# A change to a kernel

A Trainium2 kernel in raw Bass. Each change is traced through the code before it is run; then its result is given, and at the end why.

## The inputs

From the reference program:

~~~python
kernel_name = 'mk_vit_tower_cls_d1_tok_img1024_r4_9d7a92'
~~~

The reference program's inputs, by name, type and shape:

~~~text
x: float32 [64, 96, 96, 3]
cls_tok: float32 [1, 1, 256]
L0_tok_W_proj: float32 [256, 768]
L0_tok_b_proj: float32 [256]
L0_tok_pos_emb: float32 [36, 256]
L0_attn_W_qkv: float32 [256, 768]
L0_attn_b_qkv: float32 [768]
L0_attn_W_out: float32 [256, 256]
L0_attn_b_out: float32 [256]
L0_ffn_w1: float32 [1024, 256]
L0_ffn_conv_w: float32 [1024, 1, 3]
L0_ffn_conv_b: float32 [1024]
L0_ffn_w2: float32 [256, 1024]
~~~

## The kernel

This version passes the check below. Parts that the changes do not touch are left out, as marked.

~~~python
from contextlib import ExitStack
import numpy as np
import concourse.bass as bass
from concourse import mybir
F32 = mybir.dt.float32
BF16 = mybir.dt.bfloat16
ALU = mybir.AluOpType
ACT = mybir.ActivationFunctionType
AX = mybir.AxisListType
IMAGES, SIDE, CHANNELS = 64, 96, 3
PATCH = 16
GRID = SIDE // PATCH
TOKENS = GRID * GRID + 1
E = 256
HEADS = 16
DH = E // HEADS
HIDDEN = 1024
PATCH_DIM = PATCH * PATCH * CHANNELS
STRIP = PATCH * CHANNELS
# ... lines 20 to 25 stand in the diff
GROUPS = IMAGES // GI
GT = GI * TOKENS
HALF = GT // 2
HI = GI // 2
TILES = -(-GT // P)
ROWS = [min(P, GT - t * P) for t in range(TILES)]
BAND = GI * GRID
PC = PATCH_DIM // P
EC = E // P
HC = HIDDEN // P
PAIRS = GI // 2
SPAN = 64 + TOKENS
HH = HEADS // 2
TRI = 3
TK = TRI * TOKENS
NTRI = -(-HEADS // TRI)
DV = DH + 1
PITCH = TOKENS + 1
BANK = 512
# ... lines 45 to 78 stand in the diff
    ctx = ExitStack()
    with ctx:
        def sb(name, shape, dt=F32):
            return ctx.enter_context(nc.sbuf_tensor(name, shape, dt))
        def sem(name):
            return ctx.enter_context(nc.semaphore(name))
        cst = sb("cst", [P, C_ALL])
        ident, ones = cst[:, C_ID:C_ID + P], cst[:, C_ONE:C_ONE + P]
        identb = sb("identb", [P, P], BF16)
        wpT = sb("wpT", [P, PC, E])
        wqkv = sb("wqkv", [P, EC, 3 * E])
        wout = sb("wout", [P, EC, E])
        t1 = sb("t1", [P, EC, HIDDEN], BF16)
        t2 = sb("t2", [P, HC, E], BF16)
        bqk = sb("bqk", [P, 4])
        bv = sb("bv", [P, E])
        bo = sb("bo", [P, E])
        cw = sb("cw", [P, HC, 3])
        cb = sb("cb", [P, HC])
        table = sb("table", [P, TILES, E])
        wstat = sb("wstat", [P, 12])
        xr = sb("xr", [BAND, GRID, PATCH_DIM])
        patT = sb("patT", [P, PC, GT])
        h0 = sb("h0", [P, TILES, E])
# ... lines 103 to 116 stand in the diff
        PTW = NTRI * SPAN
        pT = region[:, 3 * GT:3 * GT + 2 * PTW].rearrange("p (s j q) -> p s j q", s=2, j=NTRI)
        o_tok = region[:, 3 * GT + 2 * PTW:3 * GT + 2 * PTW + 2 * E].rearrange("p (s e) -> p s e", s=2)
        assert 3 * GT + 2 * PTW + 2 * E <= HC * GT
        mxb = sb("mxb", [P, 2, HEADS])
        recb = sb("recb", [P, 2, HEADS])
        oT = xlnT
        h1 = sb("h1", [P, TILES, E])
        st2 = sb("st2", [P, TILES, 6])
# ... lines 126 to 131 stand in the diff
        rbc = sb("rbc", [P, GT])
        hs = sb("hs", [P, 2, GI * PITCH + 2])
        acc = sb("acc", [P, 3, GT])
        amax = sb("amax", [P, GT])
# ... lines 136 to 147 stand in the diff
        held = sem("held")
        vscr = nc.dram_tensor("vscr", [GT, E], F32).ap()
        tscr = nc.dram_tensor("tscr", [GT, E], F32).ap()
        S = {name: sem(name) for name in PER_GROUP}
        def upto(name, g, n=None):
            k = PER_GROUP[name]
            return g * k + (k if n is None else n) + CREDIT.get(name, 0)
        ld_cst, ld_wp, ld_w, ld_small, ld_tab, ld_w12 = (sem(n) for n in (
            "ld_cst", "ld_wp", "ld_w", "ld_small", "ld_tab", "ld_w12"))
        tab_sum, tab_stored, tab_loaded, tab_zero = (sem(n) for n in ("tab_sum", "tab_stored", "tab_loaded", "tab_zero"))
# ... lines 158 to 164 stand in the diff
        for s in range(PAIRS + 3):
            MID += [(k, s - d) for k, d in (("scores", 0), ("turn_probs", 1), ("values", 2), ("turn_out", 3))
# ... lines 167 to 180 stand in the diff
                if 0 <= c - 1 < HC:
                    order.append(("conv", c - 1))
                if 0 <= c - 2 < HC:
# ... lines 184 to 196 stand in the diff
                    if name in steps:
                        steps[name](g + 1 if name in FRONT_STEPS else g, i)
            play(FRONT0, -1)
            if "setup_end" in steps:
                steps["setup_end"]()
# ... lines 202 to 210 stand in the diff
            def load_x(g):
                for wp in range(GRID):
                    sp.dma_start(xr[:, wp, :].rearrange("p (i k) -> p i k", i=PATCH), x_v[g, wp])\
                        .then_inc(S["x_loaded"], 16)
            sp.dma_start(wp_raw, w_proj.rearrange("(m p) k -> p m k", p=P)).then_inc(ld_wp, 16)
            load_x(0)
            sp.dma_start(wqkv[:, :, :], w_qkv.rearrange("(m p) n -> p m n", p=P)).then_inc(ld_w, 16)
            sp.dma_start(wout[:, :, :], w_out.rearrange("(m p) n -> p m n", p=P)).then_inc(ld_w, 16)
            sp.dma_start(w1_raw.rearrange("p (c k) -> p c k", c=HC), w1.rearrange("(c p) k -> p c k", p=P))\
# ... lines 220 to 246 stand in the diff
        @block.gpsimd
# ... lines 248 to 265 stand in the diff
            def norm1(g, t):
# ... lines 267 to 307 stand in the diff
            act.dma_start(pt37[0:1, 0, :], cls_tok.rearrange("a b e -> (a b) e")).then_inc(ld_tab, 16)
            act.dma_start(pt37[1:TOKENS, 0, :], pos).then_inc(ld_tab, 16)
            act.dma_start(pt37[1:TOKENS, 1, :],
                          b_proj.rearrange("(a e) -> a e", a=1).to_broadcast([TOKENS - 1, E])).then_inc(ld_tab, 16)
            act.dma_start(bqk[:, :], b_qkv[0:2 * E].rearrange("(m p) -> p m", p=P),
                          allow_slow_non_contiguous=True).then_inc(ld_small, 16)
            act.dma_start(bv[:, :], b_qkv[2 * E:3 * E].rearrange("(a e) -> a e", a=1).to_broadcast([P, E]))\
                .then_inc(ld_small, 16)
            act.dma_start(bo[:, :], b_out.rearrange("(a e) -> a e", a=1).to_broadcast([P, E])).then_inc(ld_small, 16)
            act.dma_start(cw[:, :, :], conv_w.rearrange("(c p) a k -> p c (a k)", p=P)).then_inc(ld_small, 16)
            act.dma_start(cb[:, :], conv_b.rearrange("(c p) -> p c", p=P), allow_slow_non_contiguous=True).then_inc(ld_small, 32)
            act.wait_ge(tab_sum, 1)
            act.dma_start(tscr.rearrange("(b n) e -> n b e", n=TOKENS),
                          pt37[:, 0:1, :].to_broadcast([TOKENS, GI, E])).then_inc(tab_stored, 16)
# ... lines 322 to 325 left out
            act.dma_start(table[0:ROWS[-1], TILES - 1, :], tscr[full:GT]).then_inc(tab_loaded, 16)
            for k in range(3):
                act.wait_ge(wpt_filled, k + 1)
# ... lines 329 to 346 stand in the diff
                               bank(4 + t % 2)[:, 0:2 * P].rearrange("p (m q) -> p m q", m=2)[:, :, 0:r], ACT.Copy)\
                    .then_inc(S["xnt_evac"], 1)
            def qk(g, i):
                n, m = QK[i]
                act.wait_ge(S["qk_filled"], upto("qk_filled", g, i + 1))
                dst = qT if m < 2 else kT
                act.activation(dst[:, m % 2, n * HALF:(n + 1) * HALF], bank(4 + i % 2)[:, 0:HALF], ACT.Identity,
                               bias=bqk[:, m:m + 1]).then_inc(S["qk_evac"], 1)
            def scores(g, p):
                act.wait_ge(S["sub"], upto("sub", g, p + 1))
                act.activation(probs[0:SPAN, p % 3], probs[0:SPAN, p % 3], ACT.Exp).then_inc(S["probs"], 1)
            def turn_probs(g, p):
                act.wait_ge(S["pt_filled"], upto("pt_filled", g, p + 1))
                if p >= 2:
                    act.wait_ge(S["av_filled"], upto("av_filled", g, p - 1))
                act.activation(pT[0:TK, p % 2].rearrange("p (a j) q -> p a j q", a=2),
                               bank(4, 2)[0:TK].rearrange("p (a c) -> p a c", a=2)[:, :, 0:3 * SPAN]
                               .rearrange("p a (j q) -> p a j q", j=3), ACT.Copy).then_inc(S["pt_evac"], 1)
# ... lines 365 to 382 left out
            def turn_quant(g, t):
                r = ROWS[t]
                act.wait_ge(S["q1t_filled"], upto("q1t_filled", g, t + 1))
                act.activation(q1T[:, :, t * P:t * P + r],
                               bank(6 + t % 2)[:, 0:P].bitcast(BF16).rearrange("p (m q) -> p m q", m=2)[:, :, 0:r],
                               ACT.Copy).then_inc(S["q1t_evac"], 1)
# ... lines 389 to 394 left out
            def row_scale1(g, t):
                row_scale(g, t, "rb_filled", small2[:, 5, :], "dg1")
            def rbc_copy(g, _):
                act.wait_ge(S["rb_filled"], upto("rb_filled", g))
                act.activation(rbc[:, :], bank(4, 2)[:, 0:GT], ACT.Copy).then_inc(S["rbc"], 1)
            def hidden(g, c):
# ... lines 401 to 403 left out
                act.activation(acc[:, c % 3].rearrange("p (b n) -> p b n", b=GI), taps(c, 1), ACT.Identity,
# ... lines 405 to 408 left out
                act.wait_ge(S["u"], upto("u", g, c + 1))
                act.activation(acc[:, c % 3], u[:, c], ACT.Abs).then_inc(S["mag"], 1)
            def row_scale2(g, t):
# ... lines 412 to 418 stand in the diff
        def _(pe):
            def transpose(dst, src):
                n = src.shape[0]
                idt = ident if src.dtype == F32 else identb
                return pe.transpose(dst, src, idt[0:n, 0:n])
            pe.wait_ge(ld_cst, 16)
            pe.wait_ge(ld_wp, 16)
            for k in range(3):
                for a in range(2):
                    for m in range(EC):
# ... lines 429 to 431 left out
                ins.then_inc(wpt_filled, 1)
            def pixels(g, f):
# ... lines 434 to 436 left out
                if f >= 2:
                    pe.wait_ge(S["xt_evac"], upto("xt_evac", g, f - 1))
                for k in range(3):
                    ins = transpose(bank(4 + f % 2)[:, k * BAND:(k + 1) * BAND],
                                    xr[:, 3 * w + k, c * P:(c + 1) * P])
                ins.then_inc(S["xt_filled"], 1)
            def patch(g, t):
                if t == 0:
                    pe.wait_ge(wpt_ready, 3)
                    pe.wait_ge(S["xt_evac"], upto("xt_evac", g))
                if t >= 2:
                    pe.wait_ge(S["h0_added"], upto("h0_added", g, t - 1))
                r = ROWS[t]
                for c in range(PC):
# ... lines 451 to 463 stand in the diff
                if i == 0:
                    pe.wait_ge(ld_w, 32)
                    pe.wait_ge(S["xnt_evac"], upto("xnt_evac", g))
                if i >= 2:
                    pe.wait_ge(S["qk_evac"], upto("qk_evac", g, i - 1))
                for k in range(EC):
                    ins = pe.matmul(bank(4 + i % 2)[:, 0:HALF], wqkv[:, k, m * P:(m + 1) * P],
                                    xlnT[:, k, n * HALF:(n + 1) * HALF], start=(k == 0), stop=(k == EC - 1))
                ins.then_inc(S["qk_filled"], 1)
            def vals(g, t):
                r = ROWS[t]
                if t == 0:
                    pe.wait_ge(S["h0_added"], upto("h0_added", g))
                if t >= 2:
                    pe.wait_ge(S["v_ready"], upto("v_ready", g, t - 1))
                for k in range(EC):
                    ins = pe.matmul(bank(6 + t % 2)[0:r, 0:E], xlnT[:, k, t * P:t * P + r], wqkv[:, k, 2 * E:3 * E],
                                    start=(k == 0), stop=(k == EC - 1))
                ins.then_inc(S["v_filled"], 1)
            def sbank(p):
                return 2 * ((p + 1) % 2)
# ... lines 485 to 492 stand in the diff
                    pe.wait_ge(S["sub"], upto("sub", g, p - 1))
                for m in range(EC):
                    for i in range(2):
                        img = 2 * p + i
                        w = 64 if i == 0 else TOKENS
                        ins = pe.matmul(bank(sbank(p) + m)[64 * i:64 * i + w, 0:HALF],
                                        qT[:, m, img * TOKENS:img * TOKENS + w],
                                        kb[:, m, img].rearrange("p h k -> p (h k)"), start=True, stop=True)
                ins.then_inc(S["s_filled"], 1)
            def turn_probs(g, p):
                pe.wait_ge(S["probs"], upto("probs", g, p + 1))
                if p >= 1:
                    pe.wait_ge(S["pt_evac"], upto("pt_evac", g, p))
                flat = probs[:, p % 3].rearrange("p h k -> p (h k)")
                for j in range(NTRI):
                    a = triple_start(j) * TOKENS
                    ins = transpose(bank(4 + j // 3)[0:TK, (j % 3) * SPAN:(j % 3 + 1) * SPAN], flat[0:SPAN, a:a + TK])
# ... lines 510 to 517 stand in the diff
                for j in range(NTRI):
                    h, n = TRI * j, min(TRI, HEADS - TRI * j)
                    for i in range(2):
# ... lines 521 to 527 stand in the diff
                pe.wait_ge(S["o_ready"], upto("o_ready", g, p + 1))
                if p >= 1:
                    pe.wait_ge(S["ot_evac"], upto("ot_evac", g, p))
                for m in range(EC):
                    ins = transpose(bank(7)[:, m * P:m * P + SPAN], o_tok[0:SPAN, p % 2, m * P:(m + 1) * P])
                ins.then_inc(S["ot_filled"], 1)
            def project(g, t):
                r = ROWS[t]
                if t == 0:
                    pe.wait_ge(S["ot_evac"], upto("ot_evac", g))
                    pe.wait_ge(S["sub"], upto("sub", g))
                if t >= 4:
                    pe.wait_ge(S["h1"], upto("h1", g, t - 3))
# ... lines 541 to 558 left out
            def row_scale1(g, t):
                row_scale(g, t, 4, "dg1", "rb_filled")
            def hidden(g, c):
                if c == 0:
                    pe.wait_ge(S["q1t_evac"], upto("q1t_evac", g))
                    pe.wait_ge(S["h1"], upto("h1", g))
                if c >= 2:
                    pe.wait_ge(S["hs"], upto("hs", g, c - 1))
                for n in range(2):
                    for k in range(EC):
                        ins = pe.matmul(bank(2 * (c % 2) + n)[:, 0:HALF], t1[:, k, c * P:(c + 1) * P],
                                        q1T[:, k, n * HALF:(n + 1) * HALF], start=(k == 0), stop=(k == EC - 1))
                ins.then_inc(S["g_filled"], 1)
            def turn_max(g, _):
                pe.wait_ge(S["amax"], upto("amax", g))
                for t in range(TILES):
                    ins = transpose(bank(0, 2)[0:ROWS[t], t * P:(t + 1) * P], amax[:, t * P:t * P + ROWS[t]])
# ... lines 576 to 590 stand in the diff
                pe.matmul(bank(0)[:, 0:2], ones, wstat[:, 0:2], start=True, stop=True).then_inc(w_tot, 1)
                pe.wait_ge(tern, 2)
                pe.wait_ge(identb_ready, 1)
                for m in range(EC):
                    for c in range(HC):
                        ins = transpose(bank(1 + m).bitcast(BF16)[:, c * P:(c + 1) * P],
                                        tern1[:, c * E + m * P:c * E + (m + 1) * P])
                    ins.then_inc(ternT_filled, 1)
                for half in range(2):
                    if half == 1:
                        pe.wait_ge(w_step, 3)
                    for c in range(HC // 2):
                        for m in range(EC):
                            ins = transpose(bank([3, 0][half]).bitcast(BF16)[:, (2 * c + m) * P:(2 * c + m + 1) * P],
# ... lines 605 to 625 stand in the diff
                    dve.wait_ge(tab_loaded, 32)
                dve.wait_ge(S["patch_filled"], upto("patch_filled", g, t + 1))
                dve.tensor_tensor(h0[0:r, t, :], bank(6 + t % 2)[0:r, 0:E], table[0:r, t, :], ALU.add)\
                    .then_inc(S["h0_added"], 1)
                dve.wait_ge(S["h0_added"], upto("h0_added", g, t + 1))
                dve.bn_stats(st1[0:r, t, :], h0[0:r, t, :]).then_inc(S["stats1"], 1)
                dve.wait_ge(S["stats1"], upto("stats1", g, t + 1))
                dve.sem_inc(held, 1)
                dve.bn_aggr(mv1[0:r, t, :], st1[0:r, t, :]).then_inc(S["mv1"], 1)
            def norm1(g, t):
# ... lines 636 to 651 stand in the diff
                    .rearrange("p m (h k) -> p m h k", h=HH)
            def scores(g, p):
                dve.wait_ge(S["s_filled"], upto("s_filled", g, p + 1))
                mx = mxb[0:SPAN, p % 2, :].rearrange("p (m h) -> p m h", m=2)
                dve.tensor_reduce(mx, sview(p), AX.X, ALU.max).then_inc(S["mx"], 1)
                dve.wait_ge(S["mx"], upto("mx", g, p + 1))
                if p >= 3:
                    dve.wait_ge(S["pt_filled"], upto("pt_filled", g, p - 2))
                dst = probs[0:SPAN, p % 3].rearrange("p (m h) k -> p m h k", m=2)
                dve.tensor_tensor(dst, sview(p), mx.unsqueeze(3).to_broadcast([SPAN, 2, HH, TOKENS]),
                                  ALU.subtract).then_inc(S["sub"], 1)
            def values(g, p):
                dve.wait_ge(S["av_filled"], upto("av_filled", g, p + 1))
                av = bank(6)[0:SPAN, 0:HEADS * DV].rearrange("p (h d) -> p h d", d=DV)
                dve.reciprocal(recb[0:SPAN, p % 2, :], av[:, :, DH]).then_inc(S["rec"], 1)
                dve.wait_ge(S["rec"], upto("rec", g, p + 1))
                if p >= 2:
                    dve.wait_ge(S["ot_filled"], upto("ot_filled", g, p - 1))
                dve.tensor_tensor(o_tok[0:SPAN, p % 2].rearrange("p (h d) -> p h d", d=DH), av[:, :, 0:DH],
                                  recb[0:SPAN, p % 2, :].unsqueeze(2).to_broadcast([SPAN, HEADS, DH]), ALU.mult)\
                    .then_inc(S["o_ready"], 1)
            def project(g, t):
# ... lines 674 to 676 left out
                if t == 0:
                    dve.wait_ge(S["out_stored"], upto("out_stored", g, 0))
                dve.tensor_tensor(h1[0:r, t, :], bank(t % 4)[0:r, 0:E], h0[0:r, t, :], ALU.add)\
                    .then_inc(S["h1"], 1)
                dve.wait_ge(S["h1"], upto("h1", g, t + 1))
                dve.bn_stats(st2[0:r, t, :], h1[0:r, t, :]).then_inc(S["stats2"], 1)
                dve.wait_ge(S["stats2"], upto("stats2", g, t + 1))
                dve.sem_inc(held, 1)
                dve.bn_aggr(mv2[0:r, t, :], st2[0:r, t, :]).then_inc(S["mv2"], 1)
            def norm2(g, t):
                r = ROWS[t]
                if t == 0:
                    dve.wait_ge(S["rstd2"], upto("rstd2", g))
                dve.tensor_scalar(xn2[0:r, t, :], h1[0:r, t, :], mv2[0:r, t, 0:1], small2[0:r, 1, t:t + 1],
                                  ALU.subtract, ALU.mult).then_inc(S["xn2"], 1)
                dve.wait_ge(S["xn2"], upto("xn2", g, t + 1))
                dve.tensor_reduce(small2[0:r, 2, t:t + 1], xn2[0:r, t, :], AX.X, ALU.max,
                                  apply_absolute_value=True).then_inc(S["am2"], 1)
            def quant_scales(g, sm, top, a, names, wcol):
# ... lines 696 to 702 left out
                dve.tensor_scalar(sm[:, a + 2, :], sm[:, a + 4, :], QUANT_MAX, None, ALU.mult).then_inc(S[sc], 1)
# ... lines 704 to 713 left out
            def hidden(g, c):
# ... lines 715 to 721 left out
                dst = taps(c, 1).rearrange("p (n b) k -> p n b k", n=2)
                dve.tensor_tensor(dst, src, rbc[:, :].rearrange("p (n b k) -> p n b k", n=2, b=HI), ALU.mult)\
                    .then_inc(S["hs"], 1)
            def conv(g, c):
                a = acc[:, c % 3].rearrange("p (b n) -> p b n", b=GI)
                dve.wait_ge(S["acc0"], upto("acc0", g, c + 1))
                dve.scalar_tensor_tensor(out=a, in0=taps(c, 0), scalar=cw[:, c, 0:1], in1=a,
                                         op0=ALU.mult, op1=ALU.add).then_inc(S["acc1"], 1)
                dve.wait_ge(S["acc1"], upto("acc1", g, c + 1))
                dve.scalar_tensor_tensor(out=a, in0=taps(c, 2), scalar=cw[:, c, 2:3], in1=a,
                                         op0=ALU.mult, op1=ALU.add).then_inc(S["acc2"], 1)
# ... lines 733 to 738 left out
            def scale2(g, _):
# ... lines 740 to 749 left out
                dve.reciprocal(small3[:, 2, :], small3[:, 1, :]).then_inc(S["inv2"], 1)
# ... lines 751 to 753 left out
                dve.tensor_scalar(small3[:, 2, :], small3[:, 2, :], QUANT_MAX, None, ALU.mult)\
                    .then_inc(S["sc2"], 1)
            def quant2(g, c):
                if c == 0:
                    dve.wait_ge(S["sb_filled"], upto("sb_filled", g))
                dve.tensor_tensor(u[:, c], u[:, c], bank(2, 2)[:, 0:GT], ALU.mult).then_inc(S["us"], 1)
                if c >= 1:
                    round2(g, c - 1)
                if c == HC - 1:
                    round2(g, c)
# ... lines 764 to 775 stand in the diff
                        .then_inc(w_abs, 1)
                dve.wait_ge(w_tot, 1)
                dve.tensor_scalar(wstat[:, 4:6], bank(0)[:, 0:2], 1.0 / (HIDDEN * E), QUANT_EPS,
                                  ALU.mult, ALU.max).then_inc(w_step, 1)
# ... lines 780 to 783 left out
                for k, (raw, t) in enumerate(((w1_raw, tern1), (w2_raw, tern2))):
                    dve.tensor_scalar(raw, raw, wstat[:, 6 + k:7 + k], ROUND, ALU.mult, ALU.add)\
                        .then_inc(w_step, 1)
                    n += 1
                    dve.wait_ge(w_step, n)
# ... lines 789 to 794 stand in the diff
                    dve.tensor_copy(t1[:, m, :], bank(1 + m).bitcast(BF16)).then_inc(ternT_ready, 1)
                for half in range(2):
                    dve.wait_ge(ternT_filled, 3 + half)
                    dve.tensor_copy(t2[:, 4 * half:4 * half + 4, :].rearrange("p c e -> p (c e)"),
# ... lines 799 to 805 stand in the diff
    import concourse.bacc as _bacc
    from concourse.bass_utils import run_bass_kernel_spmd as _run
# ... lines 808 to 813 left out
    args.append(nc.dram_tensor("out_0_dram", (IMAGES, TOKENS, E), F32, kind="ExternalOutput").ap())
# ... lines 815 to 817 left out
~~~

## The check

Each version is built for the chip and then run in the instruction-level simulator with its race detector on. The run must end, and the outputs must be finite and agree with the reference within bounds. A version can fail by a data race, a semaphore race, a deadlock, NaN or inf, wrong values, a read of memory that it has not written, or a refusal by the build. The simulator fills memory that was never written with NaN and refuses most reads of bytes that still belong to an earlier tile.

## Change 1, to the kernel above

~~~diff
--- before.py
+++ after.py
@@ -20,6 +20,7 @@
 LN_EPS = 1e-5
 QUANT_EPS = 1e-5
 QUANT_MAX = 127.0
+ATTN_SCALE = E ** -0.5
 ROUND = 12582912.0
 P = 128
 GI = 16
@@ -45,34 +46,29 @@
 XFILLS = 2 * PC
 QFILLS = 8
 C_ID, C_ONE = 0, P
-C_MASK = 2 * P
-C_VM = C_MASK + HH
-C_ALL = C_VM + HEADS * DV
+C_SUM = 2 * P
+C_ALL = C_SUM + HEADS
 def triple_start(j):
     return min(TRI * j, HEADS - TRI)
+def slot(h):
+    return h - triple_start(h // TRI)
 def constants():
     c = np.zeros((P, C_ALL), np.float32)
     c[:, C_ID:C_ID + P] = np.eye(P)
     c[:, C_ONE:C_ONE + P] = 1.0
-    for p in range(P):
-        c[p, C_MASK + p // DH] = 1.0
     for h in range(HEADS):
-        block = h // TRI
-        slot = h - triple_start(block)
-        rows = slice(slot * TOKENS, (slot + 1) * TOKENS)
-        c[rows, C_VM + h * DV:C_VM + h * DV + DH] = 1.0 / DH
-        c[rows, C_VM + h * DV + DH] = 1.0
+        c[slot(h) * TOKENS:(slot(h) + 1) * TOKENS, C_SUM + h] = 1.0
     return c
 PER_GROUP = dict(
     x_loaded=16 * GRID, xt_filled=XFILLS, xt_evac=XFILLS, patch_filled=TILES, h0_added=TILES,
     stats1=TILES, mv1=TILES, var1=1, rstd1=1, xn1=TILES, h0b=TILES, xnt_filled=TILES, xnt_evac=TILES,
-    qk_filled=QFILLS, qk_evac=QFILLS, kb=2, v_filled=TILES, v_ready=TILES, v_stored=32, vrep=16 * TRI,
-    s_filled=PAIRS, mx=PAIRS, sub=PAIRS, probs=PAIRS, pt_filled=PAIRS, pt_evac=PAIRS, vblk=PAIRS,
+    qk_filled=QFILLS, qk_evac=QFILLS, kb0=16 * HEADS, kb1=16 * HEADS, v_filled=TILES, v_ready=TILES, v_stored=32, vblk=16 * HEADS,
+    s_filled=PAIRS, mx=PAIRS, sub=PAIRS, probs=PAIRS, pt_filled=PAIRS, pt_evac=PAIRS,
     av_filled=PAIRS, rec=PAIRS, o_ready=PAIRS, ot_filled=PAIRS, ot_evac=PAIRS,
     op_filled=TILES, h1=TILES, stats2=TILES, mv2=TILES, var2=1, rstd2=1, xn2=TILES, am2=TILES,
     clip1=1, inv1=1, sc1=1, q1s=TILES, q1=TILES, q1t_filled=TILES, q1t_evac=TILES, dg1=TILES, rb_filled=TILES,
     rbc=1, g_filled=HC, hs=HC, acc0=HC, acc1=HC, acc2=HC, u=HC, mag=HC, amax=HC, amt_filled=1, am3=2, clip2=1, inv2=1,
-    sc2=1, dg2=TILES, sb_filled=TILES, us=HC, q2=HC, y_filled=TILES, out_ready=TILES, out_stored=16 * TILES,
+    sc2=1, dg2=TILES, sb_filled=TILES, us=HC, q2=HC, y_filled=HC, out_ready=TILES, out_stored=16 * TILES,
 )
 CREDIT = dict(out_ready=1, out_stored=1)
 def build(nc, x, cls_tok, w_proj, b_proj, pos, w_qkv, b_qkv, w_out, b_out, w1, conv_w, conv_b, w2, consts, out):
@@ -103,14 +99,12 @@
         st1 = sb("st1", [P, TILES, 6])
         mv1 = sb("mv1", [P, TILES, 2])
         small1 = sb("small1", [P, 3, TILES])
-        xn1 = sb("xn1", [P, 2, E])
         xlnT = sb("xlnT", [P, EC, GT])
         qT = sb("qT", [P, EC, GT])
         kT = sb("kT", [P, EC, GT])
         kb = sb("kb", [P, EC, GI, HH, TOKENS])
         v = sb("v", [P, TILES, E])
-        vrep = sb("vrep", [TK, GI, E])
-        vblk = sb("vblk", [TK, 2, 2, HEADS, DV])
+        vblk = sb("vblk", [TK, GI, HEADS, DV])
         region = sb("region", [P, HC * GT])
         u = region[:, :].rearrange("p (c n) -> p c n", c=HC)
         probs = region[:, 0:3 * GT].rearrange("p (s h k) -> p s h k", s=3, h=HEADS)
@@ -126,6 +120,7 @@
         mv2 = sb("mv2", [P, TILES, 2])
         small2 = sb("small2", [P, 7, TILES])
         xn2 = sb("xn2", [P, TILES, E])
+        xn1 = xn2
         q1 = sb("q1", [P, 2, E], BF16)
         q1T = sb("q1T", [P, EC, GT], BF16)
         diag = sb("diag", [P, 2, P])
@@ -136,12 +131,12 @@
         small3 = sb("small3", [P, 4, TILES])
         q2 = sb("q2", [P, HC, GT], BF16)
         pt37 = xn2[0:TOKENS, 0:2, :]
-        wp_raw = kb[:, 0, :, :, :].rearrange("p a b c -> p (a b c)")[:, 0:2 * PATCH_DIM]\
-            .rearrange("p (m k) -> p m k", m=2)
+        q2_flat = q2[:, :, :].rearrange("p c n -> p (c n)")
+        wp_raw = q2_flat.bitcast(F32)[:, 0:2 * PATCH_DIM].rearrange("p (m k) -> p m k", m=2)
         w1_raw = region[:, 0:HC * E]
         w2_raw = region[:, HC * E:2 * HC * E]
-        tern1 = q2[:, :, :].rearrange("p c n -> p (c n)")[:, 0:HC * E]
-        tern2 = q2[:, :, :].rearrange("p c n -> p (c n)")[:, HC * E:2 * HC * E]
+        tern1 = q2_flat[:, 0:HC * E]
+        tern2 = q2_flat[:, HC * E:2 * HC * E]
         ps = ctx.enter_context(nc.psum_tensor("ps", [P, 8 * BANK], F32))
         def bank(b, n=1):
             return ps[:, b * BANK:(b + n) * BANK]
@@ -158,7 +153,7 @@
         cleared, wpt_filled, wpt_ready = sem("cleared"), sem("wpt_filled"), sem("wpt_ready")
         w_abs, w_tot, w_step, tern, ternT_filled, ternT_ready = (sem(n) for n in (
             "w_abs", "w_tot", "w_step", "tern", "ternT_filled", "ternT_ready"))
-        identb_ready, vones = sem("identb_ready"), sem("vones")
+        identb_ready, vones, bv_scaled = sem("identb_ready"), sem("vones"), sem("bv_scaled")
         x_v = x.rearrange("(g b) (hp i) (wp j) c -> g wp (b hp) i (j c)", b=GI, i=PATCH, j=PATCH)
         out_v = out.rearrange("(g b) n e -> g (b n) e", b=GI)
         MID = []
@@ -167,14 +162,14 @@
                     if 0 <= s - d < PAIRS]
         MID += [("project", t) for t in range(TILES)]
         def back_order(with_front):
-            f = [("pixels", i) for i in range(XFILLS)] + [("patch", 0), ("patch", 1)]
-            order = [("rstd2", 0)] + (f if with_front else [])
+            first = [("pixels", i) for i in range(XFILLS)] + [("patch", 0), ("patch", 1)]
+            front = {0: [("patch", 2)], 1: [("patch", 3)], 2: [("patch", 4), ("rstd1", 0)],
+                     3: [("norm1", t) for t in range(TILES)], 4: [("turn1", t) for t in range(TILES)],
+                     5: [("qk", 0), ("qk", 1)], 6: [("qk", 2), ("qk", 3)], 7: [("qk", 4), ("qk", 5)],
+                     8: [("qk", 6), ("qk", 7)]}
+            order = [("rstd2", 0)] + (first if with_front else [])
             order += [("norm2", t) for t in range(TILES)] + [("scale1", 0)]
             order += [("quant1", t) for t in range(TILES)] + [("row_scale1", t) for t in range(TILES)] + [("rbc", 0)]
-            front = {1: [("patch", 2)], 2: [("patch", 3)], 3: [("patch", 4), ("rstd1", 0)],
-                     4: [("norm1", t) for t in range(TILES)],
-                     5: [("qk", i) for i in range(0, 4)], 6: [("qk", i) for i in range(4, 8)],
-                     7: [("vals", t) for t in range(TILES)]}
             for c in range(HC + 2):
                 if c < HC:
                     order.append(("hidden", c))
@@ -184,13 +179,20 @@
                     order.append(("absmax", c - 2))
                 if with_front:
                     order += front.get(c, [])
-            order += [("turn_max", 0), ("scale2", 0)] + [("row_scale2", t) for t in range(TILES)]
-            order += [("quant2", c) for c in range(HC)] + [("down", t) for t in range(TILES)]
+            order += [("turn_max", 0), ("scale2", 0)]
+            if with_front:
+                order += [("vals", t) for t in range(3)]
+            order += [("row_scale2", t) for t in range(TILES)]
+            if with_front:
+                order += [("vals", t) for t in range(3, TILES)]
+            order += [("quant2", c) for c in range(HC)] + [("down", c) for c in range(HC)]
+            order += [("result", t) for t in range(TILES)]
             return order
         FRONT0 = [("pixels", i) for i in range(XFILLS)] + [("patch", t) for t in range(TILES)] + [("rstd1", 0)]\
-            + [("norm1", t) for t in range(TILES)] + [("qk", i) for i in range(QFILLS)]\
+            + [("norm1", t) for t in range(TILES)] + [("turn1", t) for t in range(TILES)]\
+            + [("qk", i) for i in range(QFILLS)]\
             + [("vals", t) for t in range(TILES)]
-        FRONT_STEPS = {"pixels", "patch", "rstd1", "norm1", "qk", "vals"}
+        FRONT_STEPS = {"pixels", "patch", "rstd1", "norm1", "turn1", "qk", "vals"}
         def run(engine, steps):
             def play(order, g):
                 for name, i in order:
@@ -202,9 +204,11 @@
             with engine.Fori(0, GROUPS - 1) as g:
                 play(MID + back_order(True), g)
             play(MID + back_order(False), GROUPS - 1)
-        QK = [(n, m) for n in range(2) for m in (2, 3, 0, 1)]
+        QK = [(n, m) for m0 in (2, 0) for n in range(2) for m in (m0, m0 + 1)]
         def taps(c, k):
             return hs[:, c % 2, k:k + GI * PITCH].rearrange("p (b n) -> p b n", b=GI)[:, :, 0:TOKENS]
+        def down_at(t):
+            return bank([0, 1, 6][t // 2])[:, (t % 2) * E:(t % 2 + 1) * E]
         block = ctx.enter_context(nc.Block())
         @block.sync
         def _(sp):
@@ -220,27 +224,46 @@
                 .then_inc(ld_w12, 16)
             sp.dma_start(w2_raw.rearrange("p (m k) -> p m k", m=EC), w2.rearrange("(m p) k -> p m k", p=P))\
                 .then_inc(ld_w12, 16)
-            def values(g):
+            def keys(g, first):
+                if not first:
+                    sp.wait_ge(S["s_filled"], upto("s_filled", g, 0))
+                    sp.sem_inc(held, 1)
+                for n in range(2):
+                    sp.wait_ge(S["qk_evac"], upto("qk_evac", g, 2 * n + 2))
+                    for m in range(EC):
+                        for h in range(HH):
+                            rows = slice(h * DH, (h + 1) * DH)
+                            sp.dma_start(kb[rows, m, n * HI:(n + 1) * HI, h, :],
+                                         kT[rows, m, n * HALF:(n + 1) * HALF].rearrange("p (b k) -> p b k", b=HI))\
+                                .then_inc(S[f"kb{n}"], 16)
+            def values(g, first):
                 sp.wait_ge(S["v_ready"], upto("v_ready", g))
                 full = (TILES - 1) * P
                 sp.dma_start(vscr[0:full].rearrange("(t p) e -> p t e", p=P), v[:, 0:TILES - 1, :])\
                     .then_inc(S["v_stored"], 16)
                 sp.dma_start(vscr[full:GT], v[0:ROWS[-1], TILES - 1, :]).then_inc(S["v_stored"], 16)
+                if not first:
+                    sp.wait_ge(S["av_filled"], upto("av_filled", g, 0))
+                    sp.sem_inc(held, 1)
                 sp.wait_ge(S["v_stored"], upto("v_stored", g))
-                for j in range(TRI):
-                    sp.dma_start(vrep[j * TOKENS:(j + 1) * TOKENS, :, :],
-                                 vscr.rearrange("(b k) e -> k b e", k=TOKENS)).then_inc(S["vrep"], 16)
+                for h in range(HEADS):
+                    sp.dma_start(vblk[slot(h) * TOKENS:(slot(h) + 1) * TOKENS, :, h, 0:DH],
+                                 vscr[:, h * DH:(h + 1) * DH].rearrange("(b k) d -> k b d", k=TOKENS))\
+                        .then_inc(S["vblk"], 16)
             def outputs(g):
                 for t in range(TILES):
                     sp.wait_ge(S["out_ready"], upto("out_ready", g, t + 1))
                     sp.dma_start(out_v[g, t * P:t * P + ROWS[t]], h1[0:ROWS[t], t, :])\
                         .then_inc(S["out_stored"], 16)
-            values(0)
+            sp.wait_ge(cleared, 9)
+            keys(0, True)
+            values(0, True)
             with sp.Fori(0, GROUPS - 1) as g:
                 sp.wait_ge(S["xt_filled"], upto("xt_filled", g))
+                sp.sem_inc(held, 1)
                 load_x(g + 1)
-                sp.wait_ge(S["vblk"], upto("vblk", g))
-                values(g + 1)
+                keys(g + 1, False)
+                values(g + 1, False)
                 outputs(g)
             outputs(GROUPS - 1)
             sp.wait_ge(S["out_stored"], upto("out_stored", GROUPS - 1))
@@ -248,18 +271,20 @@
         def _(pool):
             for dst in (mv1[:, :, :], mv2[:, :, :], small2[:, :, :], small3[:, :, :]):
                 pool.memset(dst, 1.0).then_inc(cleared, 1)
+            pool.memset(patT[:, :, :], 0.0).then_inc(cleared, 1)
+            pool.memset(small1[:, 2, :], -0.5).then_inc(cleared, 1)
+            pool.memset(vblk[:, :, :, :], 0.0).then_inc(cleared, 1)
+            pool.memset(kb[:, :, :, :, :], 0.0).then_inc(cleared, 1)
             pool.memset(hs[:, :, :], 0.0).then_inc(cleared, 1)
-            pool.memset(patT[:, :, :], 0.0).then_inc(cleared, 1)
             pool.wait_ge(ld_cst, 16)
-            for s in range(2):
-                for i in range(2):
-                    pool.tensor_scalar(vblk[:, s, i, :, DH:DV],
-                                       cst[0:TK, C_VM:C_ALL].rearrange("p (h d) -> p h d", d=DV)[:, :, DH:DV],
-                                       1.0, None, ALU.mult).then_inc(vones, 1)
+            pool.wait_ge(cleared, 9)
+            pool.tensor_scalar(vblk[:, :, :, DH],
+                               cst[0:TK, C_SUM:C_ALL].unsqueeze(1).to_broadcast([TK, GI, HEADS]),
+                               1.0, 0.0, ALU.mult, ALU.add).then_inc(vones, 1)
             def rstd1(g, _):
                 pool.wait_ge(S["mv1"], upto("mv1", g))
                 pool.sem_inc(held, 1)
-                pool.tensor_scalar(small1[:, 0, :], mv1[:, :, 1], LN_EPS, None, ALU.add).then_inc(S["var1"], 1)
+                pool.tensor_scalar(small1[:, 0, :], mv1[:, :, 1], LN_EPS, 0.0, ALU.add, ALU.add).then_inc(S["var1"], 1)
                 pool.wait_ge(S["var1"], upto("var1", g))
                 pool.tensor_tensor(small1[:, 1, :], small1[:, 0, :], small1[:, 2, :], ALU.pow)\
                     .then_inc(S["rstd1"], 1)
@@ -267,41 +292,15 @@
                 r = ROWS[t]
                 pool.wait_ge(S["xn1"], upto("xn1", g, t + 1))
                 pool.tensor_tensor(h0[0:r, t, :], h0[0:r, t, :], bo[0:r, :], ALU.add).then_inc(S["h0b"], 1)
-            def qk(g, i):
-                if i % 4 != 3:
-                    return
-                n = i // 4
-                pool.wait_ge(S["qk_evac"], upto("qk_evac", g, 4 * n + 2))
-                pool.sem_inc(held, 1)
-                for m in range(EC):
-                    for h in range(HH):
-                        ins = pool.tensor_scalar(
-                            kb[:, m, n * HI:(n + 1) * HI, h, :],
-                            kT[:, m, n * HALF:(n + 1) * HALF].rearrange("p (b k) -> p b k", b=HI),
-                            cst[:, C_MASK + h:C_MASK + h + 1], None, ALU.mult)
-                ins.then_inc(S["kb"], 1)
-            def scores(g, p):
-                if p == 0:
-                    pool.wait_ge(S["vrep"], upto("vrep", g))
-                if p >= 2:
-                    pool.wait_ge(S["av_filled"], upto("av_filled", g, p - 1))
-                mask = cst[0:TK, C_VM:C_ALL].rearrange("p (h d) -> p h d", d=DV)[:, :, 0:DH]
-                for i in range(2):
-                    ins = pool.tensor_tensor(vblk[:, p % 2, i, :, 0:DH],
-                                             vrep[:, 2 * p + i, :].rearrange("p (h d) -> p h d", d=DH),
-                                             mask, ALU.mult)
-                ins.then_inc(S["vblk"], 1)
             def rstd2(g, _):
                 pool.wait_ge(S["mv2"], upto("mv2", g))
                 pool.sem_inc(held, 1)
-                pool.tensor_scalar(small2[:, 0, :], mv2[:, :, 1], LN_EPS, None, ALU.add).then_inc(S["var2"], 1)
+                pool.tensor_scalar(small2[:, 0, :], mv2[:, :, 1], LN_EPS, 0.0, ALU.add, ALU.add).then_inc(S["var2"], 1)
                 pool.wait_ge(S["var2"], upto("var2", g))
                 pool.tensor_tensor(small2[:, 1, :], small2[:, 0, :], small1[:, 2, :], ALU.pow)\
                     .then_inc(S["rstd2"], 1)
-            pool.memset(small1[:, 2, :], -0.5).then_inc(cleared, 1)
-            pool.wait_ge(cleared, 7)
             pool.wait_ge(ld_small, 16 * 6)
-            run(pool, dict(rstd1=rstd1, norm1=norm1, qk=qk, scores=scores, rstd2=rstd2))
+            run(pool, dict(rstd1=rstd1, norm1=norm1, rstd2=rstd2))
         @block.scalar
         def _(act):
             act.dma_start(cst[:, :], consts).then_inc(ld_cst, 16)
@@ -329,18 +328,16 @@
                 act.activation(wpT[:, 2 * k:2 * k + 2, :], bank(k).rearrange("p (c e) -> p c e", c=2), ACT.Copy)\
                     .then_inc(wpt_ready, 1)
             act.wait_ge(ld_small, 16 * 6)
-            act.wait_ge(cleared, 6)
+            act.wait_ge(cleared, 9)
             def pixels(g, f):
                 c, w = divmod(f, 2)
                 act.wait_ge(S["xt_filled"], upto("xt_filled", g, f + 1))
                 dst = patT[:, c, :].rearrange("p (b n) -> p b n", b=GI)[:, :, 1:TOKENS]\
                     .rearrange("p b (h w) -> p w b h", w=GRID)
-                for k in range(3):
-                    ins = act.activation(dst[:, 3 * w + k],
-                                         bank(4 + f % 2)[:, k * BAND:(k + 1) * BAND].rearrange("p (b h) -> p b h", b=GI),
-                                         ACT.Copy)
-                ins.then_inc(S["xt_evac"], 1)
-            def norm1(g, t):
+                act.activation(dst[:, 3 * w:3 * w + 3],
+                               bank(4 + f % 2)[:, 0:3 * BAND].rearrange("p (w b h) -> p w b h", w=3, b=GI),
+                               ACT.Copy).then_inc(S["xt_evac"], 1)
+            def turn1(g, t):
                 act.wait_ge(S["xnt_filled"], upto("xnt_filled", g, t + 1))
                 r = ROWS[t]
                 act.activation(xlnT[:, :, t * P:t * P + r],
@@ -412,7 +409,7 @@
                 if t == 0:
                     act.wait_ge(S["sc2"], upto("sc2", g))
                 row_scale(g, t, "sb_filled", small3[:, 2, :], "dg2")
-            run(act, dict(pixels=pixels, norm1=norm1, qk=qk, scores=scores, turn_probs=turn_probs,
+            run(act, dict(pixels=pixels, turn1=turn1, qk=qk, scores=scores, turn_probs=turn_probs,
                           turn_out=turn_out, quant1=quant1, row_scale1=row_scale1, rbc=rbc_copy, hidden=hidden,
                           conv=conv, row_scale2=row_scale2))
         @block.tensor
@@ -451,13 +448,13 @@
                     ins = pe.matmul(bank(6 + t % 2)[0:r, 0:E], patT[:, c, t * P:t * P + r], wpT[:, c, :],
                                     start=(c == 0), stop=(c == PC - 1))
                 ins.then_inc(S["patch_filled"], 1)
-            def norm1(g, t):
+            def turn1(g, t):
                 r = ROWS[t]
                 pe.wait_ge(S["xn1"], upto("xn1", g, t + 1))
                 if t >= 2:
                     pe.wait_ge(S["xnt_evac"], upto("xnt_evac", g, t - 1))
                 for m in range(EC):
-                    ins = transpose(bank(4 + t % 2)[:, m * P:m * P + r], xn1[0:r, t % 2, m * P:(m + 1) * P])
+                    ins = transpose(bank(4 + t % 2)[:, m * P:m * P + r], xn1[0:r, t, m * P:(m + 1) * P])
                 ins.then_inc(S["xnt_filled"], 1)
             def qk(g, i):
                 n, m = QK[i]
@@ -485,8 +482,9 @@
             def scores(g, p):
                 if p == 0:
                     pe.wait_ge(S["qk_evac"], upto("qk_evac", g))
-                if p % 4 == 0:
-                    pe.wait_ge(S["kb"], upto("kb", g, 1 + p // 4))
+                if p % (PAIRS // 2) == 0:
+                    half = f"kb{2 * p // PAIRS}"
+                    pe.wait_ge(S[half], upto(half, g))
                 if p == 1:
                     pe.wait_ge(S["out_ready"], upto("out_ready", g, 0))
                 if p >= 2:
@@ -510,8 +508,9 @@
                 ins.then_inc(S["pt_filled"], 1)
             def values(g, p):
                 pe.wait_ge(S["pt_evac"], upto("pt_evac", g, p + 1))
-                pe.wait_ge(S["vblk"], upto("vblk", g, p + 1))
                 if p == 0:
+                    pe.wait_ge(vones, 1)
+                    pe.wait_ge(S["vblk"], upto("vblk", g))
                     pe.wait_ge(S["v_ready"], upto("v_ready", g))
                 if p >= 1:
                     pe.wait_ge(S["o_ready"], upto("o_ready", g, p))
@@ -521,7 +520,7 @@
                         w = 64 if i == 0 else TOKENS
                         ins = pe.matmul(bank(6)[64 * i:64 * i + w, h * DV:(h + n) * DV],
                                         pT[0:TK, p % 2, j, 64 * i:64 * i + w],
-                                        vblk[:, p % 2, i, h:h + n, :].rearrange("p h d -> p (h d)"),
+                                        vblk[:, 2 * p + i, h:h + n, :].rearrange("p h d -> p (h d)"),
                                         start=True, stop=True)
                 ins.then_inc(S["av_filled"], 1)
             def turn_out(g, p):
@@ -576,15 +575,12 @@
                 ins.then_inc(S["amt_filled"], 1)
             def row_scale2(g, t):
                 row_scale(g, t, 2, "dg2", "sb_filled")
-            def down(g, t):
-                r = ROWS[t]
-                if t == 0:
-                    pe.wait_ge(S["q2"], upto("q2", g))
-                if t >= 2:
-                    pe.wait_ge(S["out_ready"], upto("out_ready", g, t - 1))
-                for c in range(HC):
-                    ins = pe.matmul(bank(t % 2)[0:r, 0:E], q2[:, c, t * P:t * P + r], t2[:, c, :],
-                                    start=(c == 0), stop=(c == HC - 1))
+            def down(g, c):
+                pe.wait_ge(S["q2"], upto("q2", g, c + 1))
+                for t in range(TILES):
+                    r = ROWS[t]
+                    ins = pe.matmul(down_at(t)[0:r], q2[:, c, t * P:t * P + r], t2[:, c, :],
+                                    start=(c == 0 and t % 2 == 0), stop=(c == HC - 1), skip_group_check=True)
                 ins.then_inc(S["y_filled"], 1)
             def setup_end():
                 pe.wait_ge(w_abs, 2)
@@ -605,21 +601,23 @@
                                             tern2[:, m * HIDDEN + (half * 4 + c) * P:m * HIDDEN + (half * 4 + c + 1) * P])
                     ins.then_inc(ternT_filled, 1)
                 pe.wait_ge(ternT_ready, 4)
-            run(pe, dict(pixels=pixels, patch=patch, norm1=norm1, qk=qk, vals=vals, scores=scores,
+            run(pe, dict(pixels=pixels, patch=patch, qk=qk, vals=vals, scores=scores,
                          turn_probs=turn_probs, values=values, turn_out=turn_out, project=project, quant1=quant1,
-                         row_scale1=row_scale1, hidden=hidden, turn_max=turn_max, row_scale2=row_scale2, down=down,
+                         turn1=turn1, row_scale1=row_scale1, hidden=hidden, turn_max=turn_max, row_scale2=row_scale2, down=down,
                          setup_end=setup_end))
         @block.vector
         def _(dve):
             dve.memset(wstat[:, 2:3], 0.0).then_inc(S["out_ready"], 1)
             dve.memset(wstat[:, 3:4], 0.0).then_inc(S["out_stored"], 1)
-            dve.wait_ge(cleared, 7)
+            dve.wait_ge(cleared, 9)
             dve.wait_ge(ld_cst, 16)
             dve.tensor_copy(identb[:, :], ident).then_inc(identb_ready, 1)
             dve.memset(pt37[0:1, 1, :], 0.0).then_inc(tab_zero, 1)
             dve.wait_ge(tab_zero, 1)
             dve.wait_ge(ld_tab, 48)
             dve.tensor_tensor(pt37[:, 0, :], pt37[:, 0, :], pt37[:, 1, :], ALU.add).then_inc(tab_sum, 1)
+            dve.wait_ge(ld_small, 16 * 6)
+            dve.tensor_scalar(bv[:, :], bv[:, :], ATTN_SCALE, None, ALU.mult).then_inc(bv_scaled, 1)
             def patch(g, t):
                 r = ROWS[t]
                 if t == 0:
@@ -636,16 +634,17 @@
                 r = ROWS[t]
                 if t == 0:
                     dve.wait_ge(S["rstd1"], upto("rstd1", g))
-                if t >= 2:
-                    dve.wait_ge(S["xnt_filled"], upto("xnt_filled", g, t - 1))
-                dve.tensor_scalar(xn1[0:r, t % 2, :], h0[0:r, t, :], mv1[0:r, t, 0:1], small1[0:r, 1, t:t + 1],
+                dve.tensor_scalar(xn1[0:r, t, :], h0[0:r, t, :], mv1[0:r, t, 0:1], small1[0:r, 1, t:t + 1],
                                   ALU.subtract, ALU.mult).then_inc(S["xn1"], 1)
             def vals(g, t):
                 r = ROWS[t]
                 if t == 0 and not (isinstance(g, int) and g == 0):
                     dve.wait_ge(S["v_stored"], upto("v_stored", g, 0))
+                if t == 0:
+                    dve.wait_ge(bv_scaled, 1)
                 dve.wait_ge(S["v_filled"], upto("v_filled", g, t + 1))
-                dve.tensor_tensor(v[0:r, t, :], bank(6 + t % 2)[0:r, 0:E], bv[0:r, :], ALU.add)\
+                dve.scalar_tensor_tensor(out=v[0:r, t, :], in0=bank(6 + t % 2)[0:r, 0:E], scalar=ATTN_SCALE,
+                                         in1=bv[0:r, :], op0=ALU.mult, op1=ALU.add)\
                     .then_inc(S["v_ready"], 1)
             def sview(p):
                 return bank(2 * ((p + 1) % 2), 2)[0:SPAN].rearrange("p (m c) -> p m c", m=2)[:, :, 0:HALF]\
@@ -764,12 +763,14 @@
             def round2(g, c):
                 dve.wait_ge(S["us"], upto("us", g, c + 1))
                 dve.tensor_scalar(q2[:, c], u[:, c], ROUND, ROUND, ALU.add, ALU.subtract).then_inc(S["q2"], 1)
-            def down(g, t):
-                r = ROWS[t]
-                dve.wait_ge(S["y_filled"], upto("y_filled", g, t + 1))
-                dve.scalar_tensor_tensor(out=h1[0:r, t, :], in0=bank(t % 2)[0:r, 0:E], scalar=small3[0:r, 3, t:t + 1],
+            def result(g, t):
+                r = ROWS[t]
+                if t == 0:
+                    dve.wait_ge(S["y_filled"], upto("y_filled", g))
+                dve.scalar_tensor_tensor(out=h1[0:r, t, :], in0=down_at(t)[0:r], scalar=small3[0:r, 3, t:t + 1],
                                          in1=h1[0:r, t, :], op0=ALU.mult, op1=ALU.add).then_inc(S["out_ready"], 1)
             def setup_end():
+                dve.wait_ge(ld_small, 16 * 6)
                 dve.wait_ge(ld_w12, 32)
                 for k, raw in enumerate((w1_raw, w2_raw)):
                     dve.tensor_reduce(wstat[:, k:k + 1], raw, AX.X, ALU.add, apply_absolute_value=True)\
@@ -789,6 +790,7 @@
                     dve.tensor_scalar(raw, raw, ROUND, 1.0, ALU.subtract, ALU.min).then_inc(w_step, 1)
                     n += 1
                     dve.wait_ge(w_step, n)
+                    dve.wait_ge(wpt_filled, 3)
                     dve.tensor_scalar(t, raw, -1.0, None, ALU.max).then_inc(tern, 1)
                 for m in range(EC):
                     dve.wait_ge(ternT_filled, m + 1)
@@ -799,7 +801,7 @@
                                     bank([3, 0][half]).bitcast(BF16)).then_inc(ternT_ready, 1)
             run(dve, dict(patch=patch, norm1=norm1, vals=vals, scores=scores, values=values, project=project,
                           norm2=norm2, scale1=scale1, quant1=quant1, hidden=hidden, conv=conv, absmax=absmax,
-                          scale2=scale2, quant2=quant2, down=down, setup_end=setup_end))
+                          scale2=scale2, quant2=quant2, result=result, setup_end=setup_end))
 _INS = ['x', 'cls_tok', 'L0_tok_W_proj', 'L0_tok_b_proj', 'L0_tok_pos_emb', 'L0_attn_W_qkv', 'L0_attn_b_qkv',
         'L0_attn_W_out', 'L0_attn_b_out', 'L0_ffn_w1', 'L0_ffn_conv_w', 'L0_ffn_conv_b', 'L0_ffn_w2']
 def kernel(**inputs):
~~~

### Trace

1. Hunks in order.
   - Constants: `C_SUM` replaces the mask columns, and `slot` and `ATTN_SCALE` are new.
   - `PER_GROUP`: `kb0`, `kb1` and `vblk` at 16·16 = 256, `y_filled=HC`, and `vrep` gone.
   - Buffers: `xn1 = xn2`, `vrep` removed, `vblk` now `[TK, GI, HEADS, DV]`, `wp_raw` moved from `kb` to `q2`.
   - Order: `turn1` split from `norm1`, `qk` at c=5..8, `vals` after `scale2`, `down` by chunk, then `result`.
   - SP: DMAs now fill `kb` and `vblk`. Pool: nine memsets and one `vones`.
   - ACT: one evacuation per `pixels`. PE: waits on `kb0`, `kb1`, `vblk`; `down_at` uses banks 0, 1, 6. DVE: `bv` and `v` scaled; `wpt_filled` wait before the ternary weights.

2. Sizes. GI=16, TOKENS=37, GT=592, TILES=5, ROWS=128 four times and 80, PAIRS=8, HC=8, GROUPS=4. Per-partition space: `vblk` grows from 4352 to 17408 bytes, while `vrep` frees 16384, `xn1` 2048 and `cst` (536−272)·4 = 1056. The net falls by 6432 bytes.

3. Initial clears. Pool increments `cleared` four times in the loop, then for `patT`, `small1`, `vblk`, `kb` and `hs`: nine. Pool, ACT, DVE and SP all wait for 9. Could a DMA into `kb` or `vblk` meet the memset? `sp.wait_ge(cleared, 9)` stands before `keys(0, True)`. `vones` writes column DH only and the DMAs write `0:DH`, so the bytes are disjoint. PE waits `vones` and `vblk` before reading.

4. `kb` contents. New `QK` is (0,2),(0,3),(1,2),(1,3), then the q blocks. Hence n=0 keys are done at `qk_evac` 2 and n=1 at 4, which is `2 * n + 2`. Each n issues 2·8 = 16 DMAs of 16, giving 256 = `kb0`. Rows h·16..h·16+15 land in column block h and the rest stays zero, as the old mask gave. PE waits `kb0` at p=0 and `kb1` at p=4 (`2*4//8 = 1`); pairs 0–3 are images 0–7, the n=0 half.

5. Reuse of `kb` and `kT`. SP's g+1 DMAs wait `s_filled` at `upto(.., g+1, 0)` = 8(g+1), all scores of g. ACT's next write to `kT` waits `qk_filled`, which PE raises after it waited for both halves of g. Every wait is for the complete count, and the next group's increments come only after PE has passed it, so no partial fill can satisfy it.

6. `vblk` values. Head 15: block 5, `triple_start` 13, slot 2, rows 74..110; head 3 is slot 0. The matmul for j=5 takes h=15, n=1, and pT rows 74..110 hold head 15. The other rows are zero. The old factor was 1/DH = 1/16; `E ** -0.5` is 1/16. `v` is psum/16 + bv/16, so the result agrees. The sum column is 1 on the same rows.

7. `vscr` lost its old wait on `vblk`. Could stores of g+1 overtake the DMA reads of g? SP waits `v_ready(g+1)`, which follows PE's `vals(g+1)`, which follows PE's wait on all of `vblk(g)` in `values`. The chain is complete. The `vblk` overwrite waits `av_filled` of g. DVE's overwrite of `v` waits `v_stored` at (g+1)·32.

8. `wp_raw` in `q2`: 4736 bf16 is 2368 fp32, and 1536 are needed. `tern1` and `tern2` reuse it; `dve.wait_ge(wpt_filled, 3)` precedes the first write, and 3 is reached only when PE has finished all transposes of it.

9. `xn1 = xn2`. At c=3 `norm1(g+1)` overwrites what `quant1(g)` consumed; the quant readers are partly left out, but PE's hidden(0) waits all of `q1t_evac(g)` and DVE's `hidden` consumes PE's banks, so those readers have finished. PE's reads in `turn1` precede `project`, whose h1 feeds the next `norm2`. `pt37` is read by the table store; `patch` waits `tab_loaded` before any `norm1`. The wait between store and reload is in left-out lines, and this change does not alter it.

10. Banks 4–7 in the new order. `patch(2)` at c=0 uses bank 6; hidden(0) has just waited `q1t_evac`. `turn1` in banks 4/5 comes at c=4, after PE waited `hs`, whose producer reads `rbc`. `qk(0)` waits all `xnt_evac`. `vals(0)` waits all `h0_added`, so bank 6 is free of `patch(4)`. Keys 0..8 of `front` are all reached because c runs 0..9.

11. Does the `vals` split deadlock? PE: turn_max, vals 0–2, row_scale2, vals 3–4. DVE: scale2, vals 0–2, vals 3–4, quant2. ACT's `row_scale2` needs `sc2`, which DVE raises before vals. PE's vals(2) needs `v_ready` 1, which DVE gives without row_scale2. SP reaches `outputs(g)` after `values(g+1)`, whose `v_ready` comes before `down(g)`. Nothing circles.

12. `down` accumulation. For c=0: t=0 starts bank 0, clearing bits over the whole 2 KiB bank; t=1 writes columns 256:512 without start, with bits clear, so it overwrites. Bank 1 does the same with t=2,3; bank 6 holds t=4 with its own start. Later chunks add. The Trainium skill's PSUM page states this idiom for disjoint columns: flag only on the first matmul there.

13. Is bank 6 free when `down(0)` writes it? Its last reader is DVE's `vals(4)`; PE waits only `q2` ≥ 1. That increment belongs to a DVE instruction issued after `vals(4)`. The Trainium skill's TensorE page describes VectorE as strict FIFO, and its VectorE page says the next op does not start until the pipe empties, apart from ops not held. The `us` op, another semaphore wait and `round2(0)` intervene, so the read is over. Banks 0 and 1 were read by `scale2`, whose output leads through `sc2` and `sb_filled` to `q2`.

14. After `down`: `result` waits 8(g+1) `y_filled`. The next scores(0) uses banks 2,3; scores(1) on bank 0 waits `out_ready` of g complete, and values(0) on bank 6 comes after it on PE. `q2` for g+1 is written after `result(g)`.

15. Operands. `pixels` writes [P,3,16,6] from 288 contiguous columns: three free dims. `vals` has one PSUM input. Pool touches only SBUF. The `bv` scaling waits `ld_small` 96 = 16·4+32, and ACT issues all of those before its wait on `tab_sum`, which DVE raises first.

16. Weighing: no certain fault was found. The riskiest new access is `down` in bank 6 after `vals(4)`, closed by `pe.wait_ge(S["q2"], upto("q2", g, c + 1))` together with DVE order; second is the startless t=1 group, closed by the bank-wide clear. The forecast is a pass.

Verdict before the run: it passes the check (chance of passing: 82 in 100).

### Result

The version passed the check.

## Why change 1 passed

A near version failed with a semaphore race:

~~~text
SemaphoreRace: PE (I-1093) waits for semaphore $116 kb >= 256, which can be met by SP (I-65) (incremented it to 16), SP (I-66) (incremented it to 32), SP (I-67) (incremented it to 48), SP (I-68) (incremented it to 64), SP (I-69) (incremented it to 80), SP (I-70) (incremented it to 96), SP (I-71) (incremented it to 112), SP (I-72) (incremented it to 128), SP (I-73) (incremented it to 144), SP (I-74) (incremented it to 160), SP (I-75) (incremented it to 176), SP (I-76) (incremented it to 192), SP (I-77) (incremented it to 208), SP (I-78) (incremented it to 224), SP (I-79) (incremented it to 240), SP (I-80) (incremented it to 256) and also by SP (I-82) (incremented it to 272), SP (I-83) (increm [cut]
~~~

From that version to this one (the hunks that bear on the fault; 3 others are left out):

~~~diff
--- before.py
+++ after.py
@@ -63,5 +63,5 @@
     x_loaded=16 * GRID, xt_filled=XFILLS, xt_evac=XFILLS, patch_filled=TILES, h0_added=TILES,
     stats1=TILES, mv1=TILES, var1=1, rstd1=1, xn1=TILES, h0b=TILES, xnt_filled=TILES, xnt_evac=TILES,
-    qk_filled=QFILLS, qk_evac=QFILLS, kb=2 * 16 * HEADS, v_filled=TILES, v_ready=TILES, v_stored=32, vblk=16 * HEADS,
+    qk_filled=QFILLS, qk_evac=QFILLS, kb0=16 * HEADS, kb1=16 * HEADS, v_filled=TILES, v_ready=TILES, v_stored=32, vblk=16 * HEADS,
     s_filled=PAIRS, mx=PAIRS, sub=PAIRS, probs=PAIRS, pt_filled=PAIRS, pt_evac=PAIRS,
     av_filled=PAIRS, rec=PAIRS, o_ready=PAIRS, ot_filled=PAIRS, ot_evac=PAIRS,
@@ -235,5 +236,5 @@
                             sp.dma_start(kb[rows, m, n * HI:(n + 1) * HI, h, :],
                                          kT[rows, m, n * HALF:(n + 1) * HALF].rearrange("p (b k) -> p b k", b=HI))\
-                                .then_inc(S["kb"], 16)
+                                .then_inc(S[f"kb{n}"], 16)
             def values(g, first):
                 sp.wait_ge(S["v_ready"], upto("v_ready", g))
@@ -481,5 +484,6 @@
                     pe.wait_ge(S["qk_evac"], upto("qk_evac", g))
                 if p % (PAIRS // 2) == 0:
-                    pe.wait_ge(S["kb"], upto("kb", g, (1 + 2 * p // PAIRS) * 16 * HEADS))
+                    half = f"kb{2 * p // PAIRS}"
+                    pe.wait_ge(S[half], upto(half, g))
                 if p == 1:
                     pe.wait_ge(S["out_ready"], upto("out_ready", g, 0))
~~~

The place most likely to break was the first `kb` wait in PE's `scores`. SP fills `kb` with 16 DMAs for n=0 and 16 for n=1, each adding 16, and nothing between the halves waits for the first 16 to land.

The near version counted both halves on one semaphore, `kb`. Its message says PE's wait for 256 can be met by the increments to 16 through 256 and also by later ones (272 by I-82, then I-83, where the text is cut). At 16 each, 256 is the count of the 16 DMAs of n=0, so the increment to 272 is the first of n=1.

The rule is on the Trainium skill's DMA page: completion is not FIFO per issuing engine, so a count reached partly through later DMAs does not show that earlier ones have landed. PE could then have read `kb` before the n=0 half was complete.

This version increments `S[f"kb{n}"]`, and PE waits `S[half], upto(half, g)`. Each wait equals everything its half can add, 16·16 = 256 per group. The next group's increments come only after `sp.wait_ge(S["s_filled"], upto("s_filled", g, 0))`, hence after PE has passed both waits.

The `sp.sem_inc(held, 1)` lines differ too. The message does not mention them, and a version without only those was not run.

The trace in hindsight. Steps 4 and 5 decided the case: 2·8 = 16 DMAs give 256 on each of `kb0` and `kb1`, and step 5 shows that each wait needs the full count before the next group can add to it. Step 16 nevertheless named bank 6 as the riskiest place, not the `kb` fills. The added `sp.sem_inc(held, 1)` lines were never examined.

Step 9 rested partly on left-out quant and table lines, and step 13 on left-out `scale2` lines. In the simulator the pass settles the doubts over `vscr`, `xn1 = xn2`, bank 6 and the start-less matmul at t=1. It settles nothing about the chip.

To carry over. When a change moves a fill onto many DMAs, check that every increment a wait does not count is ordered after that wait or after the increments that it counts. Give separately awaited halves separate semaphores, or hold the second half until the first has been waited for.
